# A change to a kernel

A Trainium2 kernel in raw Bass. Each change is traced through the code before it is run; then its result is given, and at the end why.

## The inputs

From the reference program:

~~~python
kernel_name = 'mk_macaron_d1_jaxref_r8_ad4abf'
_drawn_inputs = setup_inputs
def setup_inputs(seed: int=0):
    np.random.seed(seed)
    _w = jnp.asarray
    def _L0_attn_setup():
        import jax, jax.numpy as jnp
        import numpy as np
        B, N, D = (4, 512, 128)
        EPS = 1e-05
        key = jax.random.key(seed)
        kx, kq, kk, kv, ka, kg, ko = jax.random.split(key, 7)
        s = D ** (-0.5)
        return {'x': jax.random.normal(kx, (B, N, D), dtype=jnp.float32), 'gamma': jnp.ones((D,), dtype=jnp.float32), 'wq': jax.random.normal(kq, (D, D), dtype=jnp.float32) * s, 'wk': jax.random.normal(kk, (D, D), dtype=jnp.float32) * s, 'wv': jax.random.normal(kv, (D, D), dtype=jnp.float32) * s, 'wa': jax.random.normal(ka, (D, 2 * D), dtype=jnp.float32) * s, 'wg': jax.random.normal(kg, (D, D), dtype=jnp.float32) * s, 'wo': jax.random.normal(ko, (D, D), dtype=jnp.float32) * s}
    _L0_attn_in = _L0_attn_setup()
    def _L0_ffn_setup():
        import jax, jax.numpy as jnp
        import numpy as np
        B, S, D, E, H = (2, 128, 128, 16, 256)
        TOP_K = 2
        TEMP = 1.0
        key = jax.random.key(seed)
        ks = jax.random.split(key, 4)
        sc_d = 1.0 / np.sqrt(D)
        sc_h = 1.0 / np.sqrt(H)
        return {'x': jax.random.normal(ks[0], (B, S, D), dtype=jnp.float32), 'Wr': jax.random.normal(ks[1], (D, E), dtype=jnp.float32) * sc_d, 'br': jnp.zeros((E,), dtype=jnp.float32), 'W1': jax.random.normal(ks[2], (E, D, H), dtype=jnp.float32) * sc_d, 'b1': jnp.zeros((E, H), dtype=jnp.float32), 'W2': jax.random.normal(ks[3], (E, H, D), dtype=jnp.float32) * sc_h, 'b2': jnp.zeros((E, D), dtype=jnp.float32)}
    _L0_ffn_in = _L0_ffn_setup()
    _d = {'L0_attn_x': _L0_attn_in['x'], 'L0_attn_gamma': _L0_attn_in['gamma'], 'L0_attn_wq': _L0_attn_in['wq'], 'L0_attn_wk': _L0_attn_in['wk'], 'L0_attn_wv': _L0_attn_in['wv'], 'L0_attn_wa': _L0_attn_in['wa'], 'L0_attn_wg': _L0_attn_in['wg'], 'L0_attn_wo': _L0_attn_in['wo'], 'L0_ffn_Wr': _L0_ffn_in['Wr'], 'L0_ffn_br': _L0_ffn_in['br'], 'L0_ffn_W1': _L0_ffn_in['W1'], 'L0_ffn_b1': _L0_ffn_in['b1'], 'L0_ffn_W2': _L0_ffn_in['W2'], 'L0_ffn_b2': _L0_ffn_in['b2']}
    _x0 = _d['L0_attn_x']
    _d['L0_attn_x'] = jax.random.normal(jax.random.fold_in(jax.random.key(seed), 1), (32, 256, 128), dtype=_x0.dtype)
    del _x0
    return _d
def setup_inputs(seed=0):
    import zlib
    import numpy as np
    out = dict(_drawn_inputs(seed))
    spreads = {'L0_attn_gamma': (1.0, 0.2),
     'L0_ffn_br': (0.0, 0.1),
     'L0_ffn_b1': (0.0, 0.1),
     'L0_ffn_b2': (0.0, 0.1)}
    factors = {}
    for name, (base, spread) in spreads.items():
        noise = np.random.default_rng([zlib.crc32(name.encode()), seed]).standard_normal(out[name].shape)
        drawn = base * np.exp(spread * noise) if base else spread * noise
        out[name] = jnp.asarray(drawn.astype(out[name].dtype))
    for name, factor in factors.items():
        out[name] = (out[name] * factor).astype(out[name].dtype)
    return out
~~~

## The kernel

This version passes the check below. Parts that the changes do not touch are left out, as marked.

~~~python
import concourse.bass as bass
from concourse import mybir
from contextlib import ExitStack
P = 128
D = 128
B, N = 32, 256
E, H = 16, 256
G = 4
T = B * N // G // P
C = N // T
BG = B // G
NT = 2 * T + E
NP = NT // 2
SLOTS = 4
XBUF = 3
EPS = 1e-5
TINY = 1e-18
ORDER = [("N", (0, 0), None), ("R", 0, 0), ("K", 0, 0, 0), ("W", 0, 0), ("N", (0, 1), None), ("R", 0, 1), ("K", 0, 1, 0),
         ("W", 0, 1), ("N", (0, 2), None), ("N", (0, 3), None), ("E", 0, 0, 0, 0, 24), ("R", 0, 2), ("G", 0, 0, 0, 4),
         ("K", 0, 2, 0), ("W", 0, 2), ("R", 0, 3), ("E", 0, 1, 0, 0, 12), ("C", 0, 0, 0, 4), ("S", 0), ("N", None, 0),
         ("T", 0), ("A0", 0), ("K", 0, 3, 0), ("A", 0), ("I", 0), ("W", 0, 3), ("A1", 0), ("G", 0, 1, 0, 4),
         ("E", 0, 1, 0, 12, 24), ("E", 0, 2, 0, 0, 12), ("A2", 0), ("A3", 0), ("C", 0, 1, 0, 4), ("S", 1),
         ("E", 0, 2, 0, 12, 24), ("N", (1, 0), 1), ("R", 1, 0), ("T", 1), ("A0", 1), ("G", 0, 2, 0, 4), ("K", 1, 0, 0),
         ("A", 1), ("C", 0, 2, 0, 3), ("I", 1), ("W", 1, 0), ("A1", 1), ("E", 0, 3, 0, 0, 24),
         ("A2", 1), ("C", 0, 2, 3, 4), ("S", 2), ("A3", 1), ("G", 0, 3, 0, 2),
         ("E", 1, 0, 0, 0, 4), ("N", (1, 1), 2), ("R", 1, 1), ("T", 2), ("A0", 2), ("G", 0, 3, 2, 4), ("K", 1, 1, 0),
         ("A", 2), ("C", 0, 3, 0, 4), ("I", 2), ("W", 1, 1), ("A1", 2), ("E", 1, 0, 0, 4, 24), ("E", 1, 1, 0, 0, 4),
         ("A2", 2), ("S", 3), ("A3", 2), ("G", 1, 0, 0, 4),
         ("E", 1, 1, 0, 4, 8), ("N", (1, 2), 3), ("R", 1, 2), ("T", 3), ("A0", 3), ("K", 1, 2, 0),
         ("A", 3), ("C", 1, 0, 0, 4), ("I", 3), ("W", 1, 2), ("A1", 3), ("E", 1, 1, 0, 8, 24), ("E", 1, 2, 0, 0, 8),
         ("A2", 3), ("A3", 3),
         ("E", 1, 2, 0, 8, 12), ("N", (1, 3), None), ("R", 1, 3), ("G", 1, 1, 0, 4), ("K", 1, 3, 0), ("W", 1, 3),
         ("C", 1, 1, 0, 4), ("E", 1, 2, 0, 12, 24), ("E", 1, 3, 0, 0, 24), ("G", 1, 2, 0, 4), ("C", 1, 2, 0, 4),
         ("G", 1, 3, 0, 4), ("C", 1, 3, 0, 4)]
HALVED = ()
SLOT = {(f, g, 0): g for f in range(2) for g in range(G)}
SLOT.update({fg + (1,): G + i for i, fg in enumerate(HALVED)})
TILES = {(f, g, h): T // 2 if (f, g) in HALVED else T for f, g, h in SLOT}
def build(nc, x, gamma, wq, wk, wv, wa, wg, wo, wr, br, w1, b1, w2, b2, out):
    f32, bf16, i32, u32 = mybir.dt.float32, mybir.dt.bfloat16, mybir.dt.int32, mybir.dt.uint32
    ALU = mybir.AluOpType
    ACT = mybir.ActivationFunctionType
    AX = mybir.AxisListType
    ds = bass.ds
    add, sub, mult = ALU.add, ALU.subtract, ALU.mult
    x_v = x.rearrange("(g b) (c l) d -> g (b c) l d", g=G, l=T)
    out_v = out.rearrange("(g b) (c l) d -> g (b c) l d", g=G, l=T)
    slots = len(set(SLOT.values()))
    rows_in = [nc.dram_tensor(f"rows_in{i}", (NT * P, D), f32, kind="Internal").ap() for i in range(slots)]
    rows_out = [nc.dram_tensor(f"rows_out{i}", (NT * P, D), f32, kind="Internal").ap() for i in range(slots)]
    up_weights = nc.dram_tensor("up_weights", (E, D, H + 2), f32, kind="Internal").ap()
    bias2_parts = nc.dram_tensor("bias2_parts", (3, E, D), bf16, kind="Internal").ap()
    kind_no = {}
# ... lines 54 to 57 left out
    gathers = []
    seen, last, pairs = {}, None, 0
    for st in ORDER:
        if st[0] == "E":
            pairs_at[st] = pairs
            pairs += st[5] - st[4]
            pairs_by[st[1:4]] = pairs
        if st[0] == "G" and st[1:3] not in gathers:
            gathers.append(st[1:3])
        ranks_by[st] = seen.get("K", 0)
        kind_no[st] = seen.get(st[0], 0)
        seen[st[0]] = kind_no[st] + 1
        psum_before[st] = last
        if st[0] in ("R", "T", "A", "E", "A3"):
            last = st
    def rows_put(f, g, half):
        rn = kind_no[("R", f, g)]
        return 16 * 2 * (T * (rn // XBUF) + (half + 1) * TILES[f, g, half])
    with ExitStack() as ctx:
        def sb(name, shape, dt):
            return ctx.enter_context(nc.sbuf_tensor(name, shape, dt))
        def sem(name):
            return ctx.enter_context(nc.semaphore(name))
        X = sb("X", [P, G, T, D], f32)
        XL = sb("XL", [P, XBUF, T, D], f32)
        WUP = sb("WUP", [P, SLOTS, 2, H + 2], f32)
        W2 = sb("W2", [P, E * H], f32)
        B2R = sb("B2R", [3, E * D], bf16)
        WA = sb("WA", [P, 6, D], f32)
        WO = sb("WO", [P, D], f32)
        WR = sb("WR", [P, E], f32)
        BR = sb("BR", [P, E], f32)
        GM = sb("GM", [P, 1], f32)
        GS = sb("GS", [P, 1], f32)
        ident = sb("ident", [P, P], f32)
        onesf = sb("onesf", [P, P], f32)
        before = sb("before", [P, P], bf16)
        ones = sb("ones", [P, P], bf16)
        iota_i = sb("iota_i", [P, NT], i32)
        iota_f = sb("iota_f", [P, NT], f32)
        keep = sb("keep", [P, E, T + 1], f32)
        IDX = sb("IDX", [P, G, T, 2], u32)
        WGT = sb("WGT", [P, G, 2, T], f32)
# ... lines 101 to 110 left out
        XT = sb("XT", [P, T * D], f32)
        LG = sb("LG", [P, T, E], f32)
        MX = sb("MX", [P, T, 8], f32)
        IX = sb("IX", [P, T, 8], u32)
        IXF = sb("IXF", [P, T, 2], f32)
# ... lines 116 to 125 left out
        rowf = sb("rowf", [P, T, 2], f32)
        tef = sb("tef", [1, NT], f32)
        tep = sb("tep", [1, NP], f32)
        xs = sb("xs", [P, 2, 4, D], f32)
        xsT = sb("xsT", [P, 2, 2 * P], f32)
        hidT = sb("hidT", [P, 2, 4 * P], f32)
        eo = sb("eo", [P, 2, 4, D], f32)
        got = sb("got", [P, T, 2, D], f32)
        kv = sb("kv", [P, T * P], f32)
        cr = sb("cr", [P, T, P], f32)
        ci = sb("ci", [P, T, P], f32)
        qg = sb("qg", [P, T * P], f32)
        S = sb("S", [P, 4 * T * P], f32)
        scratch = sb("scratch", [P, 1024], f32)
        W = T * P
        tmp = [S[:, i * W:(i + 1) * W] for i in range(4)]
        XN = kv[:].rearrange("p (l d) -> p l d", l=T)
        def spans(buf, rows, count):
            return buf.rearrange("p (f j c) -> p f j c", f=rows, j=count)
        span2, span4 = spans(S[:, 0:2 * W], 4, T // 2), spans(S[:, 2 * W:3 * W], 4, T // 4)
        span8, span16 = spans(scratch[:], 4, T // 8), spans(XT[:, 0:4 * P], 4, 1)
        before2 = spans(S[:, 3 * W:4 * W], 2, T // 2)
        Y = XT[:, 0:4 * P].rearrange("p (f b c) -> p f b c", f=4, b=BG)
        zeros = kv[:]
        b2f = S[0:E, 0:D]
        b2p = S[0:E, 1024:2048].bitcast(bf16)[:, 0:3 * D].rearrange("e (k h) -> e k h", k=3)
        hot = scratch[:, 0:512].rearrange("p (k t e) -> p k t e", k=2, t=T)
        sel = scratch[:, 512:1024].rearrange("p (k t e) -> p k t e", k=2, t=T)
        tcmp = scratch[0:1, 0:NT * E].rearrange("p (t e) -> p t e", t=NT)
        ps = [ctx.enter_context(nc.psum_tensor(f"bank{i}", [P, 512], f32)) for i in range(8)]
        x_in = [sem(f"x_in{g}") for g in range(G)]
        zeroed = [sem(f"zeroed{i}") for i in range(slots)]
        w_in, down_in, up_put = sem("w_in"), sem("down_in"), sem("up_put")
        bias_in, parts_out, bias_rows = sem("bias_in"), sem("parts_out"), sem("bias_rows")
        consts, zero_ready, parts_ready = sem("consts"), sem("zero_ready"), sem("parts_ready")
        dve_chain, pool_chain = sem("dve_chain"), sem("pool_chain")
        rank_read, x_added, gs_ready = sem("rank_read"), sem("x_added"), sem("gs_ready")
        xl_ready, xt_ps, xt_sb, logits_ps = sem("xl_ready"), sem("xt_ps"), sem("xt_sb"), sem("logits_ps")
        gap_ready, gap_exp, mask_ready, rank_ps, rows_ready = (sem("gap_ready"), sem("gap_exp"), sem("mask_ready"),
                                                             sem("rank_ps"), sem("rows_ready"))
        scattered = [sem(f"scattered{i}") for i in range(XBUF)]
        logits_read = sem("logits_read")
        norm_ready, xn_ready_act = sem("norm_ready"), sem("xn_ready_act")
        qg_ready = sem("qg_ready")
        xs_in = [sem(f"xs_in{i}") for i in range(2)]
        eo_out = [sem(f"eo_out{i}") for i in range(2)]
        up_in = [sem(f"up_in{i}") for i in range(SLOTS)]
        xsT_ps, xsT_sb, hid_ps, hid_sb = sem("xsT_ps"), sem("xsT_sb"), sem("hid_ps"), sem("hid_sb")
        eo_ps, eo_sb = sem("eo_ps"), sem("eo_sb")
        got_in = [sem(f"got_in{i}") for i in range(4)]
        combined = sem("combined")
        xn_ready, xnT_ps, xnT_sb = sem("xn_ready"), sem("xnT_ps"), sem("xnT_sb")
        proj_ps, proj_act, proj_dve = sem("proj_ps"), sem("proj_act"), sem("proj_dve")
        r2_ready, r_ready, log_ready, inv_ready = sem("r2_ready"), sem("r_ready"), sem("log_ready"), sem("inv_ready")
        m_ready = sem("m_ready")
        y_ready, wo_ps, stored = sem("y_ready"), sem("wo_ps"), sem("stored")
        block = ctx.enter_context(nc.Block())
        small_weights, down_weights, up_parts = 9 * 16, 2 * 16, 3 * 16
        @block.sync
        def _(sp):
# ... lines 186 to 200 left out
            sp.wait_ge(zero_ready, 1)
            def clear(slot):
                for i in range(NT // T):
                    sp.dma_start(rows_in[slot][i * P * T:(i + 1) * P * T, :].rearrange("(p t) d -> p (t d)", p=P),
                                 zeros).then_inc(zeroed[slot], 16)
            for g in range(G):
                clear(g)
# ... lines 208 to 212 left out
                                     w2.rearrange("e (c h) o -> c h e o", c=2)[c]).then_inc(down_in, 16)
                    sp.wait_ge(parts_ready, 1)
                    sp.dma_start(bias2_parts.rearrange("k e h -> e k h"), b2p).then_inc(parts_out, 16)
                    sp.wait_ge(parts_out, 16)
                    sp.dma_start(B2R[:], bias2_parts.rearrange("k e h -> k (e h)")).then_inc(bias_rows, 16)
                if g + 2 < G:
                    sp.dma_start(X[:, g + 2, :, :], x_v[g + 2]).then_inc(x_in[g + 2], 16)
            sp.wait_ge(up_put, up_parts)
            def experts(at, f, g, half, lo, hi):
                rn, slot = kind_no[("R", f, g)], SLOT[f, g, half]
                def load_rows(d, old=True):
                    if old:
                        sp.wait_ge(xsT_ps, at - 2 + d * 2)
                def load_weights(d, v, old=True):
                    words = sp.value_load(TE4[0:1, slot, ds(d + lo // 2, 1)], min_val=0, max_val=E ** 4 - 1)
                    for h in range(2):
                        u = 2 * v + h
                        if old:
                            sp.wait_ge(hid_sb, at + (h - 3) + d * 2)
                        for a in range(2):
                            e = (words // E ** (2 * h + a)) % E if 2 * h + a < 3 else words // E ** 3
                            sp.dma_start(WUP[:, u, a, :],
                                         up_weights[ds(e, 1), :, :].rearrange("o d h -> (o d) h")).then_inc(up_in[u], 16)
                def rows(d, v):
                    sp.dma_start(xs[:, v, :, :],
                                 rows_in[slot][ds((d + lo // 2) * 4 * P, 4 * P), :].rearrange("(q p) d -> p q d", p=P)).then_inc(xs_in[v], 16)
                sp.wait_ge(rows_ready, kind_no[("K", f, g, half)] + 1)
                load_weights(0, 0, at > 0)
                sp.wait_ge(scattered[rn % XBUF], rows_put(f, g, half))
                for d in range(2):
                    load_rows(d, at > 0)
                    rows(d, d)
                load_weights(1, 1, at > 0)
                if hi - lo > SLOTS:
                    with sp.Fori(1, (hi - lo) // SLOTS) as q:
                        for v in range(2):
                            load_rows(q * 2 + v)
                            rows(q * 2 + v, v)
                            load_weights(q * 2 + v, v)
            waiting = []
            for st in ORDER:
                if st[0] == "E":
                    experts(pairs_at[st], *st[1:])
                    for cn, g in waiting:
                        sp.wait_ge(combined, 4 * (cn + 1))
                        sp.dma_start(out_v[g], X[:, g, :, :]).then_inc(stored, 16)
                    waiting = []
                if st[0] == "C" and st[1] == 1 and st[4] == 4:
                    waiting.append((gathers.index(st[1:3]), st[2]))
            for cn, g in waiting:
                sp.wait_ge(combined, 4 * (cn + 1))
                sp.dma_start(out_v[g], X[:, g, :, :]).then_inc(stored, 16)
            sp.wait_ge(stored, 16 * G)
            for u in range(2):
                sp.wait_ge(eo_out[u], 16 * (pairs // SLOTS))
        @block.gpsimd
        def _(pool):
            chain = [0]
            def link(ins):
                chain[0] += 1
                ins.then_inc(pool_chain, 1)
                pool.wait_ge(pool_chain, chain[0])
            pool.memset(zeros, 0.0).then_inc(zero_ready, 1)
            pool.memset(ones[:], 1.0)
            link(pool.memset(onesf[:], 1.0))
            pool.affine_select(out=ident[:], in_=onesf[:], compare_op=ALU.is_equal, fill=0.0, base=0,
                               pattern=[[-1, P]], channel_multiplier=1)
            pool.affine_select(out=before[:], in_=onesf[:], compare_op=ALU.is_gt, fill=0.0, base=0,
                               pattern=[[1, P]], channel_multiplier=-1)
            link(pool.iota(iota_i[:], [[1, NT]], base=0, channel_multiplier=0))
            link(pool.memset(keep[:], 1.0))
            pool.memset(keep[:, :, 0:1], 0.0)
            pool.tensor_copy(iota_f[:], iota_i[:]).then_inc(consts, 1)
            def scatter(n, f, g, half):
                slot, tiles = SLOT[f, g, half], TILES[f, g, half]
                b = kind_no[("R", f, g)] % XBUF
                pool.wait_ge(rows_ready, n + 1)
                pool.wait_ge(zeroed[slot], 16 * (NT // T))
                for j in range(half * tiles, (half + 1) * tiles):
                    for k in range(2):
                        pool.indirect_dma_start(rows_in[slot], bass.IndirectOffsetOnAxis(IDX[:, g, j, k:k + 1], 0),
                                                XL[:, b, j, :], None).then_inc(scattered[b], 16)
            def gather(n, f, g, lo, hi):
                half = lo * T // 4 // TILES[f, g, 0]
                for u in range(2):
                    pool.wait_ge(eo_out[u], 16 * (pairs_by[f, g, half] // SLOTS))
                if n > 0:
                    pool.wait_ge(combined, n * 4)
                for j in range(lo * T // 4, hi * T // 4):
                    for k in range(2):
                        pool.indirect_dma_start(got[:, j, k, :], None, rows_out[SLOT[f, g, half]],
                                                bass.IndirectOffsetOnAxis(IDX[:, g, j, k:k + 1], 0)).then_inc(got_in[j // 4], 16)
            def normalize(n, g):
                pool.wait_ge(norm_ready, n + 1)
                for j in range(T // 2):
                    ins = pool.tensor_scalar(XN[:, j, :], X[:, g, j, :], rs[:, T + j:T + j + 1], nb[:, T + j:T + j + 1],
                                             mult, add)
                    if j % 4 == 3:
                        ins.then_inc(xn_ready, 1)
            def gate(n):
                pool.wait_ge(proj_act, 20 * (n + 1))
                pool.tensor_tensor(qg[:], qg[:], tmp[3], mult).then_inc(qg_ready, 1)
            for st in ORDER:
                if st[0] == "N" and st[1] is not None and st[2] is not None:
                    normalize(kind_no[st], st[2])
                if st[0] == "A1":
# ... lines 319 to 324 left out
        def _(act):
            def normalize(normed, g):
                act.wait_ge(norm_ready, normed)
                for j in range(T // 2, T):
                    ins = act.activation(XN[:, j, :], X[:, g, j, :], ACT.Identity,
                                         scale=rs[:, T + j:T + j + 1], bias=nb[:, T + j:T + j + 1])
                    if j % 4 == 3:
                        ins.then_inc(xn_ready_act, 1)
            def route(n):
                for i in range(4):
                    act.wait_ge(xt_ps, 4 * n + i + 1)
                    act.activation(XT[:, i * 512:(i + 1) * 512], ps[i][:], ACT.Copy).then_inc(xt_sb, 1)
            def weigh(n):
                act.wait_ge(gap_ready, n + 1)
                act.activation(gexp[:], gap[:], ACT.Exp).then_inc(gap_exp, 1)
            def experts(at, f, g, half, lo, hi):
                pairs = hi - lo
                def gelu(m, v, u):
                    act.wait_ge(hid_ps, at + m + 1)
                    for k in range(4):
                        ins = act.activation(hidT[:, v, k * P:(k + 1) * P], ps[2 + v][:, k * P:(k + 1) * P], ACT.Gelu,
                                             bias=WUP[:, u, k // 2, H + k % 2:H + k % 2 + 1])
                    ins.then_inc(hid_sb, 1)
                def move_eo(m, u, q=None):
                    act.wait_ge(eo_ps, at + m + 1)
                    if q is not None and u % 2 == 0:
                        act.wait_ge(eo_out[u // 2], 16 * (at // SLOTS + q))
                    act.activation(eo[:, u // 2, u % 2 * 2:u % 2 * 2 + 2, :].rearrange("p a b -> p (a b)"),
                                   ps[6 + u % 2][:, 0:256], ACT.Copy).then_inc(eo_sb, 1)
                def store(m, u):
                    act.wait_ge(eo_sb, at + m + 2)
                    act.dma_start(rows_out[SLOT[f, g, half]][ds((m + lo) * 2 * P, 4 * P), :].rearrange("(q p) d -> p q d", p=P),
                                  eo[:, u // 2, :, :]).then_inc(eo_out[u // 2], 16)
                def move_xsT(m, v):
                    act.wait_ge(xsT_ps, at + m + 1)
                    act.activation(xsT[:, v, :], ps[v][:, 0:256], ACT.Copy).then_inc(xsT_sb, 1)
                def step(m, u, q, static):
                    if not static or m < pairs:
                        gelu(m, u % 2, u)
                    if u % 2 == 1 and (not static or m >= 3):
                        store(m - 3, (u - 3) % SLOTS)
                    if not static or m + 2 < pairs:
                        move_xsT(m + 2, u % 2)
                    if not static or m >= 1:
                        late = q + (u - 1) // SLOTS
                        move_eo(m - 1, (u - 1) % SLOTS, late if not static or late + at > 0 else None)
                move_xsT(0, 0)
                move_xsT(1, 1)
                first = min(pairs, SLOTS if at else 2 * SLOTS)
                for m in range(first):
                    step(m, m % SLOTS, m // SLOTS, True)
                if first < pairs - SLOTS:
                    with act.Fori(first // SLOTS, pairs // SLOTS - 1) as q:
                        for u in range(SLOTS):
                            step(q * SLOTS + u, u, q, False)
                for m in range(max(first, pairs - SLOTS), pairs + 1):
                    step(m, m % SLOTS, m // SLOTS, True)
                store(pairs - 2, (pairs - 2) % SLOTS)
            def turn(n, routed):
                act.wait_ge(logits_ps, routed)
                for i in range(4):
                    act.wait_ge(xnT_ps, 4 * n + i + 1)
                    act.activation(XT[:, i * 512:(i + 1) * 512], ps[i][:], ACT.Copy, scale=GS[:, 0:1]).then_inc(xnT_sb, 1)
            def product(n, k):
                act.wait_ge(proj_ps, 24 * n + k + 1)
                return ps[(6 + k) % 8][:]
# ... lines 391 to 403 left out
            def invert(n):
                act.wait_ge(r_ready, n + 1)
                act.activation(tmp[0], tmp[2], ACT.Ln).then_inc(log_ready, 1)
                act.wait_ge(log_ready, n + 1)
                act.activation(tmp[0], tmp[0], ACT.Exp, scale=-1.0).then_inc(inv_ready, 1)
            def gate(n):
                act.activation(tmp[1], tmp[2], ACT.Sigmoid).then_inc(m_ready, 1)
                for blk in range(4):
                    cols = slice(blk * 512, (blk + 1) * 512)
                    act.activation(qg[:, cols], product(n, 16 + 2 * blk), ACT.Copy).then_inc(proj_act, 1)
                    ins = act.activation(tmp[3][:, cols], product(n, 17 + 2 * blk), ACT.Silu)
                    ins.then_inc(proj_act, 1)
# ... lines 416 to 439 left out
        def _(pe):
# ... lines 441 to 472 left out
            def rank(n):
                pe.wait_ge(mask_ready, n + 1)
                flat = mask[:].rearrange("p t e -> p (t e)")
                pe.matmul(ps[5][:, 0:T * E], before[:], flat, start=True, stop=True)
                pe.matmul(ps[5][:, T * E:2 * T * E], ones[:], flat, start=True, stop=True).then_inc(rank_ps, 1)
            def experts(st, f, g, half, lo, hi):
                at, pairs, slot = pairs_at[st], hi - lo, SLOT[f, g, half]
                free_banks(st)
                pe.wait_ge(rows_ready, kind_no[("K", f, g, half)] + 1)
                if at == 0:
                    pe.wait_ge(bias_rows, 16)
                    pe.wait_ge(down_in, down_weights)
                def turn_x(m, u, q):
                    if u % 2 == 0:
                        pe.wait_ge(xs_in[u // 2], 16 * (at // SLOTS + q + 1))
                    for a in range(2):
                        ins = pe.transpose(ps[u % 2][:, a * P:(a + 1) * P], xs[:, u // 2, u % 2 * 2 + a, :], ident[:])
                    ins.then_inc(xsT_ps, 1)
                def up(m, u, q):
                    pe.wait_ge(up_in[u], 32 * (at // SLOTS + q + 1))
                    pe.wait_ge(xsT_sb, at + m + 1)
                    for a in range(2):
                        for c in range(2):
                            k = 2 * a + c
                            ins = pe.matmul(ps[2 + u % 2][:, k * P:(k + 1) * P], WUP[:, u, a, c * P:(c + 1) * P],
                                            xsT[:, u % 2, a * P:(a + 1) * P], start=True, stop=True)
                    ins.then_inc(hid_ps, 1)
                def experts_of(m):
                    both = pe.value_load(TE2[0:1, slot, ds(m + lo, 1)], min_val=0, max_val=E * E - 1)
                    return both % E, both // E
                def down(m, v, pair, old, static):
                    pe.wait_ge(hid_sb, at + m + 1)
                    if static and m == 0 and psum_before[st][0] == "A3":
                        pe.wait_ge(x_added, 4 * (kind_no[psum_before[st]] + 1))
                    if old:
                        pe.wait_ge(eo_sb, at + m - 1)
                    for a, e in enumerate(pair):
                        o = ps[6 + v][:, a * D:(a + 1) * D]
                        for c in range(2):
                            pe.matmul(o, hidT[:, v, (2 * a + c) * P:(2 * a + c + 1) * P],
                                      W2[:, ds(e * H + c * D, D)], start=(c == 0), stop=False)
                        ins = pe.matmul(o, ones[0:3, :], B2R[:, ds(e * D, D)], start=False, stop=True)
                    ins.then_inc(eo_ps, 1)
                def step(m, u, q, static):
                    if not static or m < pairs:
                        up(m, u, q)
                    if not static or m >= 1:
                        pair = experts_of(m - 1)
                    if not static or m + 2 < pairs:
                        turn_x(m + 2, (u + 2) % SLOTS, q + (u + 2) // SLOTS)
                    if not static or m >= 1:
                        down(m - 1, (u - 1) % 2, pair, not static or m >= 3, static)
                turn_x(0, 0, 0)
                turn_x(1, 1, 0)
                for m in range(SLOTS):
                    step(m, m, 0, True)
                if pairs > 2 * SLOTS:
                    with pe.Fori(1, pairs // SLOTS - 1) as q:
                        for u in range(SLOTS):
                            step(q * SLOTS + u, u, q, False)
                for m in range(max(SLOTS, pairs - SLOTS), pairs + 1):
                    step(m, m % SLOTS, m // SLOTS, True)
            def turn(st, n):
                free_banks(st)
                for i in range(4):
                    if i < 2:
                        pe.wait_ge(xn_ready, 2 * n + i + 1)
                    else:
                        pe.wait_ge(xn_ready_act, 2 * n + i - 1)
                    for j in range(4):
                        ins = pe.transpose(ps[i][:, j * P:(j + 1) * P], XN[:, 4 * i + j, :], ident[:])
                    ins.then_inc(xnT_ps, 1)
# ... lines 545 to 564 left out
            def project(st, n, g):
                free_banks(st)
                pe.wait_ge(y_ready, n + 1)
                for i in range(4):
                    for j in range(4):
                        ins = pe.matmul(ps[4 + i][:, j * D:(j + 1) * D], kv[:, (4 * i + j) * P:(4 * i + j + 1) * P], WO[:],
                                        start=True, stop=True)
                    ins.then_inc(wo_ps, 1)
            routed = 0
            for st in ORDER:
                if st[0] == "R":
                    route(st, kind_no[st])
                    routed += 1
                if st[0] == "K" and st[3] == 0:
                    rank(kind_no[("R",) + st[1:3]])
                if st[0] == "E":
                    experts(st, *st[1:])
                if st[0] == "T":
                    turn(st, kind_no[st])
                if st[0] == "A0":
                    attention(kind_no[st], routed, ranks_by[st], range(2))
                if st[0] == "A":
                    attention(kind_no[st], routed, ranks_by[st], range(2, 24))
                if st[0] == "A3":
                    project(st, kind_no[st], st[1])
        @block.vector
        def _(dve):
            chain = [0]
            def link(ins, times=1):
                chain[0] += times
                ins.then_inc(dve_chain, 1)
                dve.wait_ge(dve_chain, chain[0])
            def measure(g, col):
                for j in range(T):
                    ins = dve.bn_stats(stats[:, col + j, :], X[:, g, j, :])
                link(ins)
            def norm(n, router, ga):
                if router is not None and router[0] == 0:
                    dve.wait_ge(x_in[router[1]], 16)
                if router is not None:
                    measure(router[1], 0)
                c = slice(0 if router else T, T if ga is None else 2 * T)
                dve.tensor_tensor(df[:, c], stats[:, c, 1], stats[:, c, 4], sub)
                dve.tensor_tensor(var[:, c], stats[:, c, 2], stats[:, c, 5], add)
                link(dve.tensor_tensor(m2[:, c], stats[:, c, 1], stats[:, c, 4], add))
                if router is not None:
                    r = slice(0, T)
                    dve.tensor_scalar(var[:, r], var[:, r], 1.0 / D, EPS, mult, add)
                    ins = dve.scalar_tensor_tensor(out=df[:, r], in0=df[:, r], scalar=0.25, in1=df[:, r], op0=mult, op1=mult)
                if ga is not None:
                    a = slice(T, 2 * T)
                    dve.tensor_scalar(var[:, a], var[:, a], (D + EPS) / D, EPS * EPS, mult, add)
                    ins = dve.scalar_tensor_tensor(out=df[:, a], in0=df[:, a], scalar=0.25 * (D + EPS), in1=df[:, a],
                                                   op0=mult, op1=mult)
                link(ins)
                link(dve.tensor_tensor(var[:, c], var[:, c], df[:, c], add))
                dve.tensor_scalar(vh[:, c], var[:, c], -0.5, None, mult)
                link(dve.tensor_scalar(rs[:, c].bitcast(i32), var[:, c].bitcast(i32), -0.5, float(0x5f3759df), mult, add))
                for _ in range(3):
                    link(dve.tensor_tensor(na[:, c], rs[:, c], rs[:, c], mult))
                    link(dve.tensor_tensor(na[:, c], na[:, c], vh[:, c], mult))
                    link(dve.scalar_tensor_tensor(out=rs[:, c], in0=na[:, c], scalar=1.5, in1=rs[:, c], op0=add, op1=mult))
                dve.scalar_tensor_tensor(out=nb[:, c], in0=m2[:, c], scalar=-0.5, in1=rs[:, c],
                                         op0=mult, op1=mult).then_inc(norm_ready, 1)
                dve.wait_ge(norm_ready, n + 1)
                if router is not None:
                    rn = kind_no[("R",) + router]
                    if rn >= XBUF:
                        dve.wait_ge(scattered[rn % XBUF], 16 * 2 * T * (rn // XBUF))
                    normalize(router[1], XL[:, rn % XBUF, :, :], 0, T, xl_ready)
                else:
                    for i in range(slots):
                        dve.wait_ge(zeroed[i], 16 * (NT // T))
                    normalize(ga, XN, T, T // 2, xn_ready)
            def normalize(g, out, col, tiles, ready):
                for j in range(tiles):
                    ins = dve.tensor_scalar(out[:, j, :], X[:, g, j, :], rs[:, col + j:col + j + 1], nb[:, col + j:col + j + 1],
                                            mult, add)
                    if j % 4 == 3:
                        ins.then_inc(ready, 1)
            def route(n, f, g):
                xl = XL[:, n % XBUF, :, :]
                dve.wait_ge(xl_ready, (T // 4) * (n + 1))
                xg = X[:, g, :, :].rearrange("p t d -> p (t d)")
# ... lines 649 to 665 left out
                dve.tensor_tensor(mask[:], hot[:, 0, :, :], hot[:, 1, :, :], add).then_inc(mask_ready, 1)
            def rank(n, f, g, half):
                slot, tiles = SLOT[f, g, half], TILES[f, g, half]
                mine = slice(half * tiles, (half + 1) * tiles)
                link(dve.memset(cnt[:] if tiles < T else cnt[:, :, 0:1], 0.0))
                dve.wait_ge(rank_ps, kind_no[("R", f, g)] + 1)
                counts = ps[5][:, T * E:2 * T * E].rearrange("p (t e) -> p e t", t=T)
# ... lines 673 to 691 left out
                dve.tensor_copy(IDX[:, g, mine, :], rowf[:, mine, :])
                link(dve.tensor_tensor(tcmp, iota_f[0:1, :].unsqueeze(2).broadcast_to([1, NT, E]),
                                       cum[0:1, :].unsqueeze(1).broadcast_to([1, NT, E]), ALU.is_ge))
                link(dve.tensor_reduce(tef[:].unsqueeze(2), tcmp, AX.X, add))
# ... lines 696 to 702 left out
            def weigh(n, g):
                dve.wait_ge(gap_exp, n + 1)
                link(dve.tensor_scalar(den[:], gexp[:], 1.0, None, add))
                link(dve.reciprocal(den[:], den[:]))
                link(dve.tensor_scalar(WGT[:, g, 0, :], den[:], 0.5, None, mult))
                link(dve.tensor_tensor(WGT[:, g, 1, :], WGT[:, g, 0, :], gexp[:], mult))
            def combine(n, g, lo, hi):
                for q in range(lo, hi):
                    dve.wait_ge(got_in[q], 16 * 8 * (n + 1))
                    for k in range(2):
# ... lines 713 to 715 left out
                        if k == 0:
                            link(ins)
                    ins.then_inc(combined, 1)
                dve.wait_ge(combined, 4 * n + hi)
            def attention(n, g):
                dve.wait_ge(proj_act, 20 * n + 8)
                dve.scalar_tensor_tensor(out=tmp[0], in0=tmp[0], scalar=TINY * TINY, in1=tmp[1],
                                         op0=add, op1=add).then_inc(r2_ready, 1)
                for blk in range(4):
                    cols = slice(blk * 512, (blk + 1) * 512)
                    dve.wait_ge(proj_act, 20 * n + 8 + blk + 1)
                    dve.wait_ge(proj_ps, 24 * n + 8 + 2 * (blk + 1))
                    dve.tensor_tensor(kv[:, cols], ps[(7 + 2 * blk) % 8][:], kv[:, cols], mult).then_inc(proj_dve, 1)
            def gate(n):
                crf, cif = cr[:].rearrange("p l c -> p (l c)"), ci[:].rearrange("p l c -> p (l c)")
                dve.wait_ge(inv_ready, n + 1)
                dve.wait_ge(proj_ps, 24 * (n + 1))
                link(dve.tensor_tensor(XT[:], tmp[2], tmp[0], mult))
                link(dve.scalar_tensor_tensor(out=tmp[0], in0=XT[:], scalar=2.0, in1=tmp[0], op0=sub, op1=mult))
                dve.wait_ge(m_ready, n + 1)
                link(dve.scalar_tensor_tensor(out=tmp[0], in0=tmp[0], scalar=-1.0, in1=tmp[1], op0=mult, op1=mult))
                dve.scalar_tensor_tensor(out=crf, in0=crf, scalar=TINY, in1=tmp[0], op0=add, op1=mult)
                link(dve.tensor_tensor(cif, cif, tmp[0], mult))
            def scan(n):
                k3, q3 = kv[:].rearrange("p (l c) -> p l c", l=T), qg[:].rearrange("p (l c) -> p l c", l=T)
                even, odd = slice(0, T, 2), slice(1, T, 2)
                half = T // 2
                u1, u2 = (XT[:, i * half * P:(i + 1) * half * P].rearrange("p (j c) -> p j c", j=half) for i in range(2))
                for o, x1, x0 in ((span2[:, 2], cr, cr), (u1, ci, ci), (span2[:, 3], cr, ci), (u2, ci, cr),
                                  (span2[:, 0], cr, k3), (span2[:, 1], ci, k3)):
# ... lines 746 to 749 left out
                link(dve.tensor_tensor(span2[:, 0], span2[:, 0], k3[:, odd, :], add))
                for low, high, m in ((span2, span4, 4), (span4, span8, 2), (span8, span16, 1)):
                    for j in range(0, m, 2):
                        w = min(m, 2)
                        p1, p2 = (XT[:, i:i + 4 * w * P].rearrange("p (f j c) -> p f j c", f=4, j=w)
                                  for i in ((0, 1024) if w == 2 else (512, 1024)))
                        first, second = slice(2 * j, 2 * (j + w), 2), slice(2 * j + 1, 2 * (j + w), 2)
                        for p, f in ((p1, 2), (p2, 3)):
                            ins = dve.tensor_tensor(p, low[:, f:f + 1, second, :].broadcast_to([P, 4, w, P]),
                                                    low[:, :, first, :], mult)
                        link(ins)
                        dve.tensor_tensor(high[:, 0:4:2, j:j + w, :], p1[:, 0:4:2], p2[:, 1:4:2], sub)
                        ins = dve.tensor_tensor(high[:, 1:4:2, j:j + w, :], p1[:, 1:4:2], p2[:, 0:4:2], add)
                        link(ins)
                    link(dve.tensor_tensor(high[:, 0:2], high[:, 0:2], low[:, 0:2, 1:2 * m:2, :], add))
                for d, rows in ((1, 4), (2, 4), (4, 4), (8, 2), (4, 2), (2, 2), (1, 2)):
                    first = 2 * d - 1 if rows == 4 or 2 * d == C else 3 * d - 1
                    to, at = slice(first, C, 2 * d), slice(first - d, C - d, 2 * d)
                    m = len(range(first, C, 2 * d))
                    p1, p2 = (XT[:, i:i + rows * BG * m].rearrange("p (f b c) -> p f b c", f=rows, b=BG)
                              for i in (512, 1024))
                    for p, f in ((p1, 2), (p2, 3)):
                        ins = dve.tensor_tensor(p, Y[:, f:f + 1, :, to].broadcast_to([P, rows, BG, m]),
                                                Y[:, 0:rows, :, at], mult)
                    link(ins)
                    link(dve.tensor_tensor(p1[:, 0:2], p1[:, 0:2], Y[:, 0:2, :, to], add))
                    dve.tensor_tensor(Y[:, 0:rows:2, :, to], p1[:, 0:rows:2], p2[:, 1:rows:2], sub)
                    link(dve.tensor_tensor(Y[:, 1:rows:2, :, to], p1[:, 1:rows:2], p2[:, 0:rows:2], add))
                dve.wait_ge(qg_ready, n + 1)
                start = before2[:, :, 0, :].rearrange("p f (b c) -> p f b c", b=BG)
                dve.memset(start[:, :, :, 0:1], 0.0)
                link(dve.tensor_copy(start[:, :, :, 1:C], Y[:, 0:2, :, 0:C - 1]))
                for low, m in ((span8, 1), (span4, 2), (span2, 4)):
                    gap_ = half // m
                    at, to = slice(0, half, gap_), slice(gap_ // 2, half, gap_)
                    p1 = XT[:, 512:512 + 2 * m * P].rearrange("p (f j c) -> p f j c", f=2, j=m)
                    p2 = scratch[:] if m == 4 else XT[:, 1024:1024 + 2 * m * P]
                    p2 = p2.rearrange("p (f j c) -> p f j c", f=2, j=m)
                    for p, f in ((p1, 2), (p2, 3)):
                        ins = dve.tensor_tensor(p, low[:, f:f + 1, 0:2 * m:2, :].broadcast_to([P, 2, m, P]),
                                                before2[:, :, at, :], mult)
                    link(ins)
                    dve.tensor_tensor(before2[:, 0, to, :], p1[:, 0], p2[:, 1], sub)
                    link(dve.tensor_tensor(before2[:, 1, to, :], p1[:, 1], p2[:, 0], add))
                    link(dve.tensor_tensor(before2[:, :, to, :], before2[:, :, to, :], low[:, 0:2, 0:2 * m:2, :], add))
                h, ai_h = span2[:, 0], span2[:, 1]
# ... lines 796 to 798 left out
                link(dve.tensor_tensor(h, h, k3[:, even, :], add))
                dve.tensor_tensor(k3[:, 1:T - 1:2, :], before2[:, 0, 1:half, :], q3[:, 1:T - 1:2, :], mult)
                dve.tensor_tensor(k3[:, T - 1, :], span16[:, 0, 0, :], q3[:, T - 1, :], mult)
                dve.tensor_tensor(k3[:, even, :], h, q3[:, even, :], mult).then_inc(y_ready, 1)
            def add_attention(n, g):
                for i in range(4):
                    dve.wait_ge(wo_ps, 4 * n + i + 1)
                    xq = X[:, g, 4 * i:4 * i + 4, :].rearrange("p t d -> p (t d)")
                    dve.tensor_tensor(xq, ps[4 + i][:], xq, add).then_inc(x_added, 1)
                dve.wait_ge(x_added, 4 * (n + 1))
# ... lines 809 to 814 left out
            dve.wait_ge(w_in, small_weights)
            for st in ORDER:
                if st[0] == "S":
                    measure(st[1], T)
# ... lines 819 to 830 left out
                if st[0] == "A1":
                    gate(kind_no[st])
                if st[0] == "A2":
                    scan(kind_no[st])
                if st[0] == "A3":
                    add_attention(kind_no[st], st[1])
_INS = ["L0_attn_x", "L0_attn_gamma", "L0_attn_wq", "L0_attn_wk", "L0_attn_wv", "L0_attn_wa", "L0_attn_wg", "L0_attn_wo",
        "L0_ffn_Wr", "L0_ffn_br", "L0_ffn_W1", "L0_ffn_b1", "L0_ffn_W2", "L0_ffn_b2"]
def kernel(**inputs):
# ... lines 840 to 844 left out
    for name in _INS:
        a = np.ascontiguousarray(inputs[name])
        arrays["in_" + name] = a
        args.append(nc.dram_tensor("in_" + name, a.shape, mybir.dt.from_np(a.dtype), kind="ExternalInput").ap())
    args.append(nc.dram_tensor("out_0", (B, N, D), mybir.dt.float32, kind="ExternalOutput").ap())
# ... lines 850 to 852 left out
~~~

## The check

Each version is built for the chip and then run in the instruction-level simulator with its race detector on. The run must end, and the outputs must be finite and agree with the reference within bounds. A version can fail by a data race, a semaphore race, a deadlock, NaN or inf, wrong values, a read of memory that it has not written, or a refusal by the build. The simulator fills memory that was never written with NaN and refuses most reads of bytes that still belong to an earlier tile. The race detector takes semaphore waits and drains, with what follows from them, as order. Queue order serves between TensorE's matmuls and transposes, except in the row-tile case below; on another engine it does not order a compute instruction's write after an earlier compute instruction's read, whatever the distance. It also counts as data races, when nothing orders them, two engines on one PSUM bank and 32-partition quadrant, reads included; two matmuls from different row tiles of one tiling mode into one bank and quadrant; and two Pool instructions in which different Q7 cores both read or both write the same 16 partitions, the cores being counted from each operand's start partition. A wait on an engine's compute instruction covers its earlier compute instructions. Most reads of SBUF or PSUM bytes last written under another tensor's name are refused, padding included.

## Change 1, to the kernel above

~~~diff
--- before.py
+++ after.py
@@ -15,24 +15,26 @@
 XBUF = 3
 EPS = 1e-5
 TINY = 1e-18
-ORDER = [("N", (0, 0), None), ("R", 0, 0), ("K", 0, 0, 0), ("W", 0, 0), ("N", (0, 1), None), ("R", 0, 1), ("K", 0, 1, 0),
-         ("W", 0, 1), ("N", (0, 2), None), ("N", (0, 3), None), ("E", 0, 0, 0, 0, 24), ("R", 0, 2), ("G", 0, 0, 0, 4),
-         ("K", 0, 2, 0), ("W", 0, 2), ("R", 0, 3), ("E", 0, 1, 0, 0, 12), ("C", 0, 0, 0, 4), ("S", 0), ("N", None, 0),
+ORDER = [("N", (0, 0), None), ("R", 0, 0), ("K", 0, 0, 0), ("K", 0, 0, 1), ("W", 0, 0), ("N", (0, 1), None), ("R", 0, 1),
+         ("E", 0, 0, 0, 0, 4), ("K", 0, 1, 0), ("W", 0, 1), ("N", (0, 2), None), ("E", 0, 0, 0, 4, 16), ("R", 0, 2), ("N", (0, 3), None),
+         ("G", 0, 0, 0, 2), ("E", 0, 0, 1, 0, 16), ("G", 0, 0, 2, 4), ("C", 0, 0, 0, 2), ("K", 0, 2, 0), ("W", 0, 2),
+         ("R", 0, 3), ("E", 0, 1, 0, 0, 8), ("C", 0, 0, 2, 4), ("S", 0), ("N", None, 0),
          ("T", 0), ("A0", 0), ("K", 0, 3, 0), ("A", 0), ("I", 0), ("W", 0, 3), ("A1", 0), ("G", 0, 1, 0, 4),
-         ("E", 0, 1, 0, 12, 24), ("E", 0, 2, 0, 0, 12), ("A2", 0), ("A3", 0), ("C", 0, 1, 0, 4), ("S", 1),
-         ("E", 0, 2, 0, 12, 24), ("N", (1, 0), 1), ("R", 1, 0), ("T", 1), ("A0", 1), ("G", 0, 2, 0, 4), ("K", 1, 0, 0),
+         ("E", 0, 1, 0, 8, 24), ("E", 0, 2, 0, 0, 8), ("A2", 0), ("A3", 0), ("C", 0, 1, 0, 4), ("S", 1),
+         ("E", 0, 2, 0, 8, 24), ("N", (1, 0), 1), ("R", 1, 0), ("T", 1), ("A0", 1), ("G", 0, 2, 0, 4), ("K", 1, 0, 0),
          ("A", 1), ("C", 0, 2, 0, 3), ("I", 1), ("W", 1, 0), ("A1", 1), ("E", 0, 3, 0, 0, 24),
          ("A2", 1), ("C", 0, 2, 3, 4), ("S", 2), ("A3", 1), ("G", 0, 3, 0, 2),
          ("E", 1, 0, 0, 0, 4), ("N", (1, 1), 2), ("R", 1, 1), ("T", 2), ("A0", 2), ("G", 0, 3, 2, 4), ("K", 1, 1, 0),
          ("A", 2), ("C", 0, 3, 0, 4), ("I", 2), ("W", 1, 1), ("A1", 2), ("E", 1, 0, 0, 4, 24), ("E", 1, 1, 0, 0, 4),
-         ("A2", 2), ("S", 3), ("A3", 2), ("G", 1, 0, 0, 4),
-         ("E", 1, 1, 0, 4, 8), ("N", (1, 2), 3), ("R", 1, 2), ("T", 3), ("A0", 3), ("K", 1, 2, 0),
+         ("A2", 2), ("S", 3), ("A3", 2), ("G", 1, 0, 0, 2),
+         ("E", 1, 1, 0, 4, 8), ("N", (1, 2), 3), ("R", 1, 2), ("T", 3), ("A0", 3), ("G", 1, 0, 2, 4), ("K", 1, 2, 0),
          ("A", 3), ("C", 1, 0, 0, 4), ("I", 3), ("W", 1, 2), ("A1", 3), ("E", 1, 1, 0, 8, 24), ("E", 1, 2, 0, 0, 8),
          ("A2", 3), ("A3", 3),
-         ("E", 1, 2, 0, 8, 12), ("N", (1, 3), None), ("R", 1, 3), ("G", 1, 1, 0, 4), ("K", 1, 3, 0), ("W", 1, 3),
-         ("C", 1, 1, 0, 4), ("E", 1, 2, 0, 12, 24), ("E", 1, 3, 0, 0, 24), ("G", 1, 2, 0, 4), ("C", 1, 2, 0, 4),
-         ("G", 1, 3, 0, 4), ("C", 1, 3, 0, 4)]
-HALVED = ()
+         ("E", 1, 2, 0, 8, 12), ("N", (1, 3), None), ("R", 1, 3), ("G", 1, 1, 0, 4), ("K", 1, 3, 0), ("K", 1, 3, 1), ("W", 1, 3),
+         ("C", 1, 1, 0, 4), ("E", 1, 2, 0, 12, 24), ("E", 1, 3, 0, 0, 16), ("G", 1, 2, 0, 4),
+         ("C", 1, 2, 0, 4), ("E", 1, 3, 1, 0, 16), ("G", 1, 3, 0, 2), ("C", 1, 3, 0, 2), ("G", 1, 3, 2, 4),
+         ("C", 1, 3, 2, 4)]
+HALVED = ((0, 0), (1, 3))
 SLOT = {(f, g, 0): g for f in range(2) for g in range(G)}
 SLOT.update({fg + (1,): G + i for i, fg in enumerate(HALVED)})
 TILES = {(f, g, h): T // 2 if (f, g) in HALVED else T for f, g, h in SLOT}
@@ -136,14 +138,14 @@
         ci = sb("ci", [P, T, P], f32)
         qg = sb("qg", [P, T * P], f32)
         S = sb("S", [P, 4 * T * P], f32)
-        scratch = sb("scratch", [P, 1024], f32)
+        scratch = sb("scratch", [P, 512 + NT * E], f32)
         W = T * P
         tmp = [S[:, i * W:(i + 1) * W] for i in range(4)]
         XN = kv[:].rearrange("p (l d) -> p l d", l=T)
         def spans(buf, rows, count):
             return buf.rearrange("p (f j c) -> p f j c", f=rows, j=count)
         span2, span4 = spans(S[:, 0:2 * W], 4, T // 2), spans(S[:, 2 * W:3 * W], 4, T // 4)
-        span8, span16 = spans(scratch[:], 4, T // 8), spans(XT[:, 0:4 * P], 4, 1)
+        span8, span16 = spans(scratch[:, 0:1024], 4, T // 8), spans(XT[:, 0:4 * P], 4, 1)
         before2 = spans(S[:, 3 * W:4 * W], 2, T // 2)
         Y = XT[:, 0:4 * P].rearrange("p (f b c) -> p f b c", f=4, b=BG)
         zeros = kv[:]
@@ -151,7 +153,7 @@
         b2p = S[0:E, 1024:2048].bitcast(bf16)[:, 0:3 * D].rearrange("e (k h) -> e k h", k=3)
         hot = scratch[:, 0:512].rearrange("p (k t e) -> p k t e", k=2, t=T)
         sel = scratch[:, 512:1024].rearrange("p (k t e) -> p k t e", k=2, t=T)
-        tcmp = scratch[0:1, 0:NT * E].rearrange("p (t e) -> p t e", t=NT)
+        tcmp = scratch[0:1, 512:512 + NT * E].rearrange("p (t e) -> p t e", t=NT)
         ps = [ctx.enter_context(nc.psum_tensor(f"bank{i}", [P, 512], f32)) for i in range(8)]
         x_in = [sem(f"x_in{g}") for g in range(G)]
         zeroed = [sem(f"zeroed{i}") for i in range(slots)]
@@ -260,9 +262,11 @@
                 if st[0] == "C" and st[1] == 1 and st[4] == 4:
                     waiting.append((gathers.index(st[1:3]), st[2]))
             for cn, g in waiting:
-                sp.wait_ge(combined, 4 * (cn + 1))
-                sp.dma_start(out_v[g], X[:, g, :, :]).then_inc(stored, 16)
-            sp.wait_ge(stored, 16 * G)
+                for i in range(2):
+                    sp.wait_ge(combined, 4 * cn + 2 * (i + 1))
+                    half = slice(i * T // 2, (i + 1) * T // 2)
+                    sp.dma_start(out_v[g][:, half, :], X[:, g, half, :]).then_inc(stored, 16)
+            sp.wait_ge(stored, 16 * (G + len(waiting)))
             for u in range(2):
                 sp.wait_ge(eo_out[u], 16 * (pairs // SLOTS))
         @block.gpsimd
@@ -783,7 +787,7 @@
                     gap_ = half // m
                     at, to = slice(0, half, gap_), slice(gap_ // 2, half, gap_)
                     p1 = XT[:, 512:512 + 2 * m * P].rearrange("p (f j c) -> p f j c", f=2, j=m)
-                    p2 = scratch[:] if m == 4 else XT[:, 1024:1024 + 2 * m * P]
+                    p2 = scratch[:, 0:1024] if m == 4 else XT[:, 1024:1024 + 2 * m * P]
                     p2 = p2.rearrange("p (f j c) -> p f j c", f=2, j=m)
                     for p, f in ((p1, 2), (p2, 3)):
                         ins = dve.tensor_tensor(p, low[:, f:f + 1, 0:2 * m:2, :].broadcast_to([P, 2, m, P]),
~~~

### Trace

1. The hunks, in order.
- Hunk 1 alters `ORDER` and sets `HALVED = ((0, 0), (1, 3))`. Through these it alters `SLOT`, `TILES`, `slots`, `rows_in`, `rows_out`, `zeroed`, and the counts on `scattered`, `rows_ready` and `eo_out`.
- Hunk 2 grows `scratch` to `512 + NT * E` = 1280 floats and keeps `span8` on its first 1024.
- Hunk 3 moves `tcmp` to columns 512..1279.
- Hunk 4 splits the last output store in two (`combined`, `stored`).
- Hunk 5 keeps the scan's `p2` on 1024 columns.

2. Slots. `T` is 16 and `NT` is 48. `SLOT` gains `(0,0,1)` → 4 and `(1,3,1)` → 5, so `slots` is 6. `TILES` is 8 for the four halves. One half has 8·128·2 = 2048 rows, or 16 row tiles, and 16 experts can add at most 16 partial tiles. That is 32 tiles, or 16 pairs. `ORDER` gives `(0,0,0)` 4+12, `(0,0,1)` 16, and 16 for each half of `(1,3)`. Counts agree.

3. Are slots 4 and 5 cleared? `for g in range(G): clear(g)` covers 0 to 3, and `scatter` waits `zeroed[slot]` for 48. The lines directly after the call are left out, so a clear of 4 and 5 cannot be confirmed or denied. The DVE wait over `range(slots)` is written for any number of slots. No finding.

4. Expert loops. Starting pairs `at` are 0, 4, 16, 32, 40, 56 and so on, all multiples of `SLOTS`.
- For the first E (4 pairs, `at` 0), SP loads `rows` for d = 0, 1 and skips the Fori since 4 > 4 is false.
- ACT has `first = min(4, 8)` = 4, then step 4. `store(0,0)` comes at m = 3 and `store(2,2)` at the end. `late + at` stays 0, so no `eo_out` wait is needed: no `eo` slot is reused.
- The second E (12 pairs, `at` 4): `move_eo(0,0)` waits `eo_out[0] >= 16`, exactly the first store. PE runs m = 0..3, Fori(1,2) covers 4..7, then 8..12.
- For 16 pairs PE and ACT run Fori(1,3) and then m = 12..16, while SP runs Fori(1,4).
- WUP reuse at `at` 4, d 0, h 0 waits `hid_sb >= 1`, the gelu that last read slot 0.

All trips cover their pairs. `free_banks` is partly left out; no new kind of neighbour was found that the printed part contradicts.

5. The two ranks of a halved group. PE runs `rank` only for `st[3] == 0`. DVE reads `ps[5]` in both K(0,0,0) and K(0,0,1), each after `rank_ps >= 1`. Can PE overwrite bank 5 between them? The next rank waits `mask_ready >= 2`, which DVE posts in R(0,1), after both K in DVE order, and a wait on an engine's compute instruction covers its earlier compute instructions. Closed.

6. `hot` must live through K(0,0,1). The old `tcmp` at 0..767 would overwrite `hot` at 0..511 after the first half; the new one starts at 512 and touches only `sel` and the added tail. `tcmp` is written by `tensor_tensor` before `tensor_reduce` reads it, and they are linked. The full producer of `sel` is partly left out. `p2` at m = 4 needs 2·4·128 = 1024 columns, and `span8` 4·2·128 = 1024: both slices fit. Growth of `scratch` is 1 KiB per partition. Some tensors are left out, so no total can be formed.

7. Gathers and combines. `half = lo * T // 4 // TILES[f, g, 0]`: lo 0 gives 0, lo 2 gives 8 // 8 = 1. For unhalved groups lo 2 gives 8 // 16 = 0. G(0,0,0,2) waits `eo_out[u]` for 16·16/4 = 64 and G(0,0,2,4) for 128. Could later stores on `eo_out` fill the count of 64 early? `move_eo` waits the previous store on that buffer before refilling it, so one store per semaphore is in flight. Closed. `got_in[j // 4]` gives each quarter its own semaphore, so the partial gathers do not mix.

8. The tail. C(1,0), C(1,1) and C(1,2) are flushed at later E entries, the last at E(1,3,1). At the end `waiting` holds only `(7, 3)`. SP waits `combined` 28+2 = 30, stores tiles 0..7, then waits 32 and stores 8..15. DVE posts one per quarter in queue order. The two reads of `X` are disjoint, and `stored` reaches 16·(3+2) = 80 = 16·(G+1). Correct.

9. Deadlock? Pool meets scatters of K(0,0,0), K(0,0,1) and K(0,1,0) before G(0,0,0,2), so E(0,0,0) and E(0,1) have their rows. G(0,0,2,4) follows E(0,0,1) and precedes the scatter of K(0,2,0), needed by E(0,2). DVE's C(0,0,0,2) precedes K(0,2,0), and its gather needs only E(0,0,0). No cycle in the printed order.

10. The scatter counts. `scatter` posts `.then_inc(scattered[b], 16)` with `b = kind_no[("R", f, g)] % XBUF`. Both halves of (0,0) have R number 0, so b is 0 for both: 16 DMAs for half 0 and 16 more for half 1, on one semaphore. SP waits `sp.wait_ge(scattered[rn % XBUF], rows_put(f, g, half))`; for half 0 that is 16·2·(0+8) = 256, and for half 1 512.

11. Can increments of half 1 reach the semaphore before half 0 has landed? Pool issues half 1 after `rows_ready >= 2` and `zeroed[4]`, both of which concern ranking and clearing, not the landing of half 0. No wait on `scattered[0]` stands in `scatter`, and the next Pool work after 16 DMAs is the other 16. SP's wait for 256 does not hold Pool back. So up to 32 DMAs are in flight, for a total of 512, against a threshold of 256.

12. Is issue order enough? The Trainium skill, DMA: Bandwidth & Descriptors, states that a DMA's increment is made of separate +1 writes from engines that finish independently, and that two DMAs in flight on one semaphore let the later one's early completions fill the earlier one's count. One engine still behind in half 0 can be made up by others already in half 1. The count of 256 then passes, and `rows(0, 0)` reads `rows_in[0]` with some rows not yet scattered. A possible rescue by one shared queue does not hold, since the same page gives no completion order across engines.

13. Was this wait partial before? With `HALVED = ()`, `TILES` was 16, so the threshold was 512 per group and the whole group's increments were needed. The next user of `scattered[0]`, R(0,3), could not start until DVE's wait for 512. The change makes the threshold partial. (1,3) repeats it: b = 7 % 3 = 1, with thresholds 32·(32+8) = 1280 and 1536.

14. Weighing. Expert counts, bank 5, `tcmp`, the split store and the gathers close. Clearing of slots 4 and 5 and the SBUF total rest on unseen lines. What stands is SP's wait for 256 on `scattered[0]`, which half 1's increments can meet in place of half 0's; the stale read of `rows_in[0]` follows from it. The first failure forecast is a semaphore race at that wait. The doubt is how strictly the detector treats scatters issued on one Pool queue; if it takes them in order, the version passes.

Verdict before the run: it fails with a semaphore race (chance of passing: 42 in 100).

### Result

The version failed with a semaphore race.

~~~text
SemaphoreRace: SP (I-138) waits for semaphore $133 scattered0 >= 256, which can be met by Pool (I-3485) (incremented it to 16), Pool (I-3488) (incremented it to 32), Pool (I-3491) (incremented it to 48), Pool (I-3494) (incremented it to 64), Pool (I-3497) (incremented it to 80), Pool (I-3500) (incremented it to 96), Pool (I-3503) (incremented it to 112), Pool (I-3506) (incremented it to 128), Pool (I-3509) (incremented it to 144), Pool (I-3512) (incremented it to 160), Pool (I-3515) (incremented it to 176), Pool (I-3518) (incremented it to 192), Pool (I-3521) (incremented it to 208), Pool (I-3524) (incremented it to 224), Pool (I-3527) (incremented it to 240), Pool (I-3530) (incremented it to 256) and also by Pool (I-3535) (incremented it to 272), Pool (I-3538) (incremented it to 288), Pool (I-3541) (incremented it to 304), Pool (I-3544) (incremented it to 320), Pool (I-3547) (incremente
~~~

## Trying a fix

Steps 10 to 12 found this. SP's I-138 is the wait for 256; I-3485 to I-3530 are half 0's sixteen scatters, I-3535 onward half 1's, where the message is cut. Pool must await half 0 before half 1; the same line serves (1,3), at 1280 on `scattered[1]`.

~~~diff
--- before.py
+++ after.py
@@ -293,4 +293,6 @@
                 pool.wait_ge(rows_ready, n + 1)
                 pool.wait_ge(zeroed[slot], 16 * (NT // T))
+                if half:
+                    pool.wait_ge(scattered[b], rows_put(f, g, 0))
                 for j in range(half * tiles, (half + 1) * tiles):
                     for k in range(2):
~~~

Half 1's increments now follow every increment that makes up 256 or 1280, so none can stand in for them. The totals 512 and 1536 stay, and DVE's `XL` reuse wait is unchanged. The new wait needs only scatters that Pool has already issued, so it closes no cycle. What remains is a fault hidden so far, in the left-out clearing of slots 4 and 5 or in the left-out rank lines; the printed counts agree, which favours a pass. Chance of passing: 86 in 100.

The patched version passed the check.

The run confirms the cause and the patch: with half 1's scatters held until half 0 has landed, the check passes at both halved groups, though the patched version was not run on a chip. The patch cures the fault. It gives up the overlap of the two halves' scatters and holds Pool meanwhile. A semaphore for each half would keep that overlap, but DVE's wait before it refills `XL` would then have to cover both.

## Why change 1 failed

A wait for at least a count is safe from other increments that could fill that count only if they are ordered after the wait, or after the increments it counted; half 1's were neither. Before, each threshold took a whole group, and DVE's wait kept the next user out.

A chip could be harmed too: the Trainium skill's page "DMA: Bandwidth & Descriptors" reports stale reads, seen on trn2 in one test program.

The trace in hindsight. The forecast was right. Steps 10 to 12 decided it, and their 256, 512 and 16 DMAs per half recount correctly. Step 4 calls `free_banks` partly left out, where none of its body is printed.

Step 14's "if it takes them in order, the version passes" did not come about: the detector gave no order to scatters issued from Pool without a wait. Step 12 had already refused that rescue.

Step 7 closed the gathers on counts. It did not weigh that a gather names all NT·P = 6144 rows of `rows_out`, where a half writes 4096. The patched version leaves this so and passes, so the check does not object.

Step 3's clearing of slots 4 and 5 and step 6's space total rested on left-out lines. The patched version alters neither, was built and ran to its end with `scatter` waiting for 48 on `zeroed[slot]`, so both are settled for this check.

To carry over. When a change splits a batch of DMAs that post to one semaphore, check whether the first part's wait threshold can be met by the second part's increments while both are in flight. If so, that wait does not establish that the first part has landed.
